# A change to a kernel

A Trainium2 kernel in raw Bass. Each change is traced through the code before it is run; then its result is given, and at the end why.

## The inputs

From the reference program:

~~~python
kernel_name = 'mk_macaron_d1_jaxref_r8_f5e803'
_drawn_inputs = setup_inputs
def setup_inputs(seed: int=0):
    np.random.seed(seed)
    _w = jnp.asarray
    def _L0_attn_setup():
        import jax, jax.numpy as jnp
        import numpy as np
        NUM_HEADS = 16
        EPS = float(jnp.finfo(jnp.float32).eps)
        def rms_norm(x, w):
            ms = jnp.mean(x * x, axis=-1, keepdims=True)
            return x * jax.lax.rsqrt(ms + EPS) * w
        key = jax.random.key(seed)
        k = jax.random.split(key, 5)
        B, N, D = (4, 256, 128)
        Dh = D // NUM_HEADS
        return {'x': jax.random.normal(k[0], (B, N, D), dtype=jnp.float32), 'Wq': jax.random.normal(k[1], (D, D), dtype=jnp.float32) * 0.02, 'Wk': jax.random.normal(k[2], (D, D), dtype=jnp.float32) * 0.02, 'Wv': jax.random.normal(k[3], (D, D), dtype=jnp.float32) * 0.02, 'Wo': jax.random.normal(k[4], (D, D), dtype=jnp.float32) * 0.02, 'qn_w': jnp.ones((Dh,), dtype=jnp.float32), 'kn_w': jnp.ones((Dh,), dtype=jnp.float32)}
    _L0_attn_in = _L0_attn_setup()
    def _L0_ffn_setup():
        import jax, jax.numpy as jnp
        import numpy as np
        K = 2
        key = jax.random.key(seed)
        ks = jax.random.split(key, 7)
        B, S, D, E = (2, 256, 128, 8)
        H = 4 * D
        sd = 1.0 / np.sqrt(D)
        sh = 1.0 / np.sqrt(H)
        return {'x': jax.random.normal(ks[0], (B, S, D), jnp.float32), 'Wr': jax.random.normal(ks[1], (D, E), jnp.float32) * sd, 'br': jax.random.normal(ks[2], (E,), jnp.float32) * sd, 'W1': jax.random.normal(ks[3], (E, D, H), jnp.float32) * sd, 'b1': jax.random.normal(ks[4], (E, H), jnp.float32) * sd, 'W2': jax.random.normal(ks[5], (E, H, D), jnp.float32) * sh, 'b2': jax.random.normal(ks[6], (E, D), jnp.float32) * sh}
    _L0_ffn_in = _L0_ffn_setup()
    _d = {'L0_attn_x': _L0_attn_in['x'], 'L0_attn_Wq': _L0_attn_in['Wq'], 'L0_attn_Wk': _L0_attn_in['Wk'], 'L0_attn_Wv': _L0_attn_in['Wv'], 'L0_attn_Wo': _L0_attn_in['Wo'], 'L0_attn_qn_w': _L0_attn_in['qn_w'], 'L0_attn_kn_w': _L0_attn_in['kn_w'], 'L0_ffn_Wr': _L0_ffn_in['Wr'], 'L0_ffn_br': _L0_ffn_in['br'], 'L0_ffn_W1': _L0_ffn_in['W1'], 'L0_ffn_b1': _L0_ffn_in['b1'], 'L0_ffn_W2': _L0_ffn_in['W2'], 'L0_ffn_b2': _L0_ffn_in['b2']}
    _x0 = _d['L0_attn_x']
    _d['L0_attn_x'] = jax.random.normal(jax.random.fold_in(jax.random.key(seed), 1), (4, 1024, 128), dtype=_x0.dtype)
    del _x0
    return _d
def setup_inputs(seed=0):
    import zlib
    import numpy as np
    out = dict(_drawn_inputs(seed))
    spreads = {'L0_attn_qn_w': (1.0, 0.6), 'L0_attn_kn_w': (1.0, 0.6)}
    factors = {'L0_attn_Wq': 5.068, 'L0_attn_Wk': 4.381, 'L0_attn_Wv': 3.987, 'L0_attn_Wo': 4.207}
    for name, (base, spread) in spreads.items():
        noise = np.random.default_rng([zlib.crc32(name.encode()), seed]).standard_normal(out[name].shape)
        drawn = base * np.exp(spread * noise) if base else spread * noise
        out[name] = jnp.asarray(drawn.astype(out[name].dtype))
    for name, factor in factors.items():
        out[name] = (out[name] * factor).astype(out[name].dtype)
    return out
~~~

## The kernel

This version passes the check below. Parts that the changes do not touch are left out, as marked.

~~~python
from contextlib import ExitStack
import concourse.bass as bass
from concourse import mybir
F32 = mybir.dt.float32
F16 = mybir.dt.float16
I32 = mybir.dt.int32
ALU = mybir.AluOpType
ACT = mybir.ActivationFunctionType
AX = mybir.AxisListType
P = 128
BATCH, N, D = 4, 1024, 128
E, HID = 8, 512
HC = HID // P
TILES = BATCH * N // P
SIZES = ((4, 8, 8, 12), (16, 8, 8))
GROUPS = max(len(sizes) for sizes in SIZES)
PIECES = 3
GT = max(max(sizes) for sizes in SIZES)
ST = 256
SUB = ST // P
FULL = 2 * TILES * P // ST
NST = FULL + E - 1
ENDS = tuple(tuple(max(0, 2 * sum(sizes[:g + 1]) * P // ST - (E - 1)) for g in range(len(sizes) - 1)) + (NST,)
             for sizes in SIZES)
LEVELS = ((8, 16), (16, 24))
CAP = BATCH * N + ST
ROWS = E * CAP + (NST - FULL) * ST
DUMMY = E * CAP // ST - FULL
# ... lines 29 to 40 left out
XD = D + 2
NOROW = 1 << 20
BIG = 3e38
class Group:
    def __init__(self, f, g):
        self.f, self.g, self.ph = f, g, len(SIZES[0]) * f + g
# ... lines 47 to 50 left out
        self.plan = PIECES * f + self.pieces
# ... lines 52 to 55 left out
        self.quads = range((f * TILES + self.start) // 4, (f * TILES + self.start + self.tiles) // 4)
        self.cols = slice(self.start, self.start + self.tiles)
        self.scattered = 16 * 2 * sum(SIZES[i][g] for i in range(f + 1))
        self.at = self.start if f == 0 and g < 2 else 0
STAGE = [[Group(f, g) for g in range(len(SIZES[f]))] for f in range(2)]
FIRST, SECOND = STAGE
PHASES = FIRST + SECOND
def whole(f, t):
# ... lines 64 to 66 left out
    if t < far:
        return 2 * far * P // ST + E - 1 + max(0, STAGE[f][-1].start - far)
# ... lines 69 to 71 left out
HEADS = 16
DH = D // HEADS
SCALE = DH ** -0.5
EPS_RMS = 1.1920928955078125e-07
BT = N // P
QUADS = HEADS // 4
SLOTS = 4
KROWS = SLOTS * DH
# ... lines 80 to 82 left out
VW = 16
# ... lines 84 to 90 left out
class Plan:
    def __init__(self, blocks, bank, after=None, apart=()):
        self.blocks = blocks
        keys = list(after.event) if after else []
        self.bank = dict(after.bank) if after else {}
        keys += [(kind, n) for block in blocks for kind, n, step in block if step is not None]
        self.event = {key: i for i, key in enumerate(keys)}
        for i, key in enumerate(keys):
            self.bank.setdefault(key, bank(i, *key))
        self.apart = {key: i + 1 for i, key in enumerate(key for key in keys if key in apart)}
        self.emptied = {key: i + 1 for i, key in enumerate(key for key in keys if key not in apart)}
        self.former = {}
        last = {}
        for key in keys:
            self.former[key] = last.get(self.bank[key])
            last[self.bank[key]] = key
def turned(t):
    return [("turn_qk", t, 0)]
def project(b):
    items = []
# ... lines 111 to 121 stand in the diff
def combines(tiles):
    return [("combine", t, None) for t in tiles]
def norm(q, kind="norm"):
    return [(kind, (q, part), None) for part in range(4)]
def rsqrt_of(first, last):
    return [("rsqrt", (first, last, part), None) for part in range(4)]
def first_batch():
    blocks = [combines(range(4)), norm(0)]
    blocks.append(combines((4, 5)) + [("turn_x", 0, 0), ("qkv", 0, 1)])
    blocks.append(combines((6, 7)) + [("qkv", 1, 0), ("turn_x", 2, 1), ("sums", 0, None), ("sums", 1, None)])
    blocks.append(norm(1) + [("qkv", 2, 0), ("qkv", 3, 1)])
    blocks.append([("turn_x", 4, 0), ("sums", 2, None), ("sums", 3, None), ("qkv", 4, 1)])
    blocks.append([("qkv", 5, 0), ("turn_x", 6, 1), ("sums", 4, None), ("sums", 5, None)])
    blocks.append([("qkv", 6, 0), ("qkv", 7, 1), ("sums", 6, None), ("sums", 7, None)])
    blocks.append(rsqrt_of(0, BT) + [("split", 0, None)])
    blocks.append([("split", 1, None), ("turn_qk", 0, 0), ("turn_qk", 1, 1)])
    blocks.append([("split", 2, None), ("turn_qk", 2, 1), ("split", 3, None)])
    blocks.append([("turn_qk", 3, 0), ("split", 4, None), ("turn_qk", 4, 1)])
    return [[] for _ in range(NST - len(blocks))] + blocks
def pick(ph):
    return [("pick", (ph, k), None) for k in range(2)]
def routing(ph):
    quads = PHASES[ph].quads
    items = [("r_turn", quads[0], 0)]
    for q in quads:
        items += [("r_turn", q + 1, 0)] * (q + 1 in quads) + [("router", q, 0)]
    return items + pick(ph) + [("count", ph, 0), ("place", ph, None)]
def fast_plan():
    plan = [[]]
    r, A, B = SECOND[0].quads[0], SECOND[0].ph, SECOND[1].ph
# ... lines 152 to 155 left out
    for K in range(NB + 4):
# ... lines 157 to 203 left out
        if K == 21:
            items.append(("router", r, 7))
        if K == 22:
            items.append(("r_turn", r + 1, 7))
        if K == 23:
            items = items[:1] + [("router", r + 1, 1)] + items[1:]
        if K == 24:
            items = items[:1] + [("r_turn", r + 2, 1)] + items[1:2] + [("router", r + 2, 3)] + items[2:]
        if K == 25:
            items = items[:1] + [("r_turn", r + 3, 1)] + items[1:2] + [("router", r + 3, 3)] + items[2:3] + pick(A)[:1] + items[3:] + pick(A)[1:]
            items += [("count", A, 7), ("place", A, None)]
        if K == 27:
            items.append(("plan", A, None))
        if K == 28:
            items.append(("r_turn", r + 4, 7))
        if K == 29:
            items = items[:2] + [("assign", A, None), ("router", r + 4, 3)] + items[2:] + [("r_turn", r + 5, 6)]
        if K == 30:
            items = items[:1] + [("router", r + 5, 1)] + items[1:2] + pick(B)[:1] + items[2:] + pick(B)[1:]
            items += [("count", B, 7), ("place", B, None)]
        if K >= NB:
            n = K - 4
            turn_o = [(kind, m, 0) for kind, m, _ in turn_o]
            items = evac + turn_o + [("turn_a", n, 0)] * (K == NB) + [("turn_a", n + 1, 0)] * (n + 1 < NB) + [("wo", n, 0)]
        steps = [step for _, _, step in items if step is not None]
        assert steps == sorted(steps), (K, items)
        plan.append(items)
    return plan
def general_plan():
    plan = []
    for b in range(BATCH):
# ... lines 235 to 241 left out
        for G in SECOND[:2]:
            if b == (G.start + G.tiles) // BT:
                items += [x for n in G.quads for x in norm(n - TILES // 4, "rnorm")] + routing(G.ph)
                if G is SECOND[0]:
                    items += [("plan", G.ph, None), ("assign", G.ph, None)]
        plan.append(items)
    plan[-1] += norm(SECOND[2].quads[0] - TILES // 4, "rnorm")
    return plan
def routes():
    def turn(quads):
        return [("r_turn", n, 0) for n in quads]
    def router(quads):
        return [("router", n, 0) for n in quads]
    def places(G):
        return [("count", G.ph, 0), ("place", G.ph, None)]
# ... lines 257 to 269 stand in the diff
               places(SECOND[2]), plan(SECOND[2])[:1], [], plan(SECOND[2])[1:], [],
               [("gates", SECOND[0].ph, None), ("gates", SECOND[1].ph, None)], [], [], [], [("gates", SECOND[2].ph, None)]]]
    for f in range(2):
        beside[f] += [[] for _ in range(NST - len(beside[f]))]
    for t in range(CLOSED):
        beside[1][29 + t // 3 if t < 16 else 35 + (t - 16) // 2].append(("close", t, None))
    return blocks + beside[0] + beside[1], beside, ahead
PREFIX = Plan(first_batch(), lambda i, kind, n: 7)
FAST = Plan(fast_plan(), lambda i, kind, n: 6 + i % 2 if kind in ("turn_a", "wo") and n >= NB - 4 else 7, PREFIX)
GENERAL = Plan(general_plan(), lambda i, kind, n: 6 + i % 2, PREFIX)
_blocks, BESIDE, _ahead = routes()
STARTING = sum(step is not None for block in _blocks[:_ahead] for _, _, step in block)
TURNS = [("r_turn", n) for n in range(TILES // 4)]
ROUTES = Plan(_blocks, lambda i, kind, n: 7 if i >= STARTING else i % 4, apart=TURNS)
class Link:
    def __init__(self, eng, sem, at=0):
        self.eng, self.sem, self.at = eng, sem, at
# ... lines 287 to 290 left out
def build(nc, x_in, wq, wk, wv, wo, qn, kn, wr, br, w1, b1, w2, b2, out):
    xs_dram = nc.dram_tensor("sorted_x", [ROWS, XD], F32).ap()
    y_dram = nc.dram_tensor("chosen_y", [2 * TILES * P, D], F32).ap()
    with ExitStack() as ctx:
        def sb(name, shape, dt=F32):
            return ctx.enter_context(nc.sbuf_tensor(name, shape, dt))
        def sem(name):
            return ctx.enter_context(nc.semaphore(name))
        psum = ctx.enter_context(nc.psum_tensor("psum", [P, 8, 512], F32))
        bank = [psum[:, i, :] for i in range(8)]
        ident = sb("ident", [P, P])
        ones = sb("ones", [P, P])
        before = sb("before", [P, P])
# ... lines 304 to 312 left out
        zeros = sb("zeros", [P, SUB, XD])
# ... lines 314 to 321 left out
        w_rows = sb("w_rows", [P, 4, D])
        w8 = sb("w8", [P, 3, DH])
        ident_h = sb("ident_h", [P, P], F16)
        wview = [w[:, :].rearrange("p (e s) -> p e s", e=E) for w in weights]
        X = sb("X", [P, TILES, D])
# ... lines 327 to 356 left out
        gate = [sb(f"gate{k}", [P, TILES]) for k in range(2)]
# ... lines 358 to 381 left out
        xst = carve([P, 2, ST])
        wbuf = carve([P, 2, WSTEP])
        hid = carve([P, 2, HC, ST])
        yt = carve([P, 2, ST])
# ... lines 386 to 397 left out
        V = sb("V", [P, 2, BT, HEADS, VW])
# ... lines 399 to 401 left out
        ss = sb("ss", [P, BT, 2 * HEADS])
        rs = sb("rs", [P, BT, 2 * HEADS])
        rst = sb("rst", [P, BT, 2 * HEADS])
        qh = sb("qh", [P, 2, 2 * D])
        stack = sb("stack", [P, 2, 2, HEADS, SLOTS, DH], F16)
# ... lines 407 to 421 left out
        g_v = arena[:, 2624:2624 + BT * 4 * VW].rearrange("p (c r v) -> p c r v", c=BT, r=4)
# ... lines 423 to 447 left out
        w_turned = sem("w_turned")
        w_copied = sem("w_copied")
        a_loaded = sem("a_loaded")
        w_again = sem("w_again")
        x_loaded = [sem(f"x_loaded{g}") for g in range(TILES // 4)]
        r_loaded = sem("r_loaded")
        w_loaded = sem("w_loaded")
        b_loaded = sem("b_loaded")
        spare_in = sem("spare_in")
# ... lines 457 to 462 stand in the diff
        bias_in = sem("bias_in")
        xn_ready = sem("xn_ready")
        scaled = sem("scaled")
        xn_act = sem("xn_act")
        turns_read = sem("turns_read")
        diff_ready = sem("diff_ready")
        gate_exp = sem("gate_exp")
        r_full = sem("r_full")
        r_read = sem("r_read")
        picks = sem("picks")
        routed = sem("routed")
        scattered = [sem(f"scattered{g}") for g in range(GROUPS)]
# ... lines 475 to 490 left out
        def full(pl):
            return r_full if pl is ROUTES else aux_full
        def freed(pl, key):
            if key in pl.apart:
                return turns_read, pl.apart[key]
            return (r_read if pl is ROUTES else aux_read), pl.emptied[key]
        def turned_rows(n):
            if any(n in G.quads for G in SECOND[:2]):
                return own[:, 4 * (n % 2):4 * (n % 2) + 4, :].rearrange("p s d -> p (s d)")
            return xt[:, n % 2, :]
        block = ctx.enter_context(nc.Block())
# ... lines 502 to 508 left out
        @block.sync
        def _(sp):
# ... lines 511 to 522 left out
            sp.dma_start(br_sb[:, :], br.rearrange("(a e) -> a e", a=1).to_broadcast([P, E])).then_inc(r_loaded, 16)
            sp.wait_ge(consts, 1)
# ... lines 525 to 528 left out
            for i, w in enumerate((wq, wk, wv, wo)):
                sp.dma_start(w_rows[:, i, :], w).then_inc(a_loaded, 16)
            for i, w in enumerate((qn, kn)):
                sp.dma_start(w8[:, i, :], w.rearrange("(a d) -> a d", a=1).to_broadcast([P, DH]))\
                    .then_inc(a_loaded, 16)
            load_weights(0, w_loaded)
            def part(dram, at):
                return dram[bass.ds(at, ST), :].rearrange("(j p) d -> p j d", p=P)
            blank = zeros[:, :, :]
            for i in range(NST - FULL):
                sp.dma_start(part(xs_dram, E * CAP + i * ST), blank).then_inc(spare_in, 16)
            def experts(f):
                def load(n):
                    N = f * NST + n
                    for G in STAGE[f]:
                        if n == G.first:
                            if G.pieces:
                                sp.wait_ge(planned, G.plan)
                            sp.wait_ge(scattered[G.g], G.scattered)
# ... lines 548 to 552 left out
                    at = sp.value_load(r_at[0:1, n:n + 1], min_val=0, max_val=ROWS - ST)
# ... lines 554 to 564 left out
                def blank_ends():
                    sp.wait_ge(planned, STAGE[f][-1].plan)
                    for e in range(E):
                        at = sp.value_load(fill_at[0:1, e:e + 1], min_val=0, max_val=E * CAP - ST)
# ... lines 569 to 597 left out
        @block.gpsimd
        def _(pool):
            link = Link(pool, pool_link)
            link(pool.memset(zeros[:, :, :], 0.0))
            pool.memset(zeros[:, :, D], float(NOROW)).then_inc(consts, 1)
            link(pool.memset(ident[:, :], 0.0))
            pool.affine_select(out=ident[:, :], in_=ident[:, :], compare_op=ALU.not_equal, fill=1.0, base=0,
                               pattern=[[-1, P]], channel_multiplier=1).then_inc(consts, 1)
            link(pool.memset(before[:, :], 0.0))
            pool.affine_select(out=before[:, :], in_=before[:, :], compare_op=ALU.is_ge, fill=1.0, base=0,
                               pattern=[[-1, P]], channel_multiplier=1).then_inc(consts, 1)
            pool.iota(erow_i[:, :], pattern=[[-1, E]], base=E, channel_multiplier=0)
            pool.iota(ecap_i[:, :], pattern=[[CAP, E]], base=0, channel_multiplier=0)
            pool.iota(etile_i[:, :], pattern=[[0, PIECES], [CAP // ST, E]], base=0, channel_multiplier=0)
# ... lines 612 to 620 left out
            pool.memset(ones[:, :], 1.0).then_inc(consts, 1)
            def scatter(G):
                pool.wait_ge(routed, G.ph + 1)
                for i in range(G.start, G.start + G.tiles):
                    for k in range(2):
                        pool.indirect_dma_start(xs_dram, bass.IndirectOffsetOnAxis(ap=dest[:, k, i:i + 1], axis=0),
                                                XN[:, i, :], None).then_inc(scattered[G.g], 16)
            def send(f, n):
                N = f * NST + n
# ... lines 630 to 639 left out
            def normalise(t, alink):
                heads = qh[:, t % 2, :].rearrange("p (h d) -> p h d", d=DH)
                keys = heads[:, HEADS:, :]
# ... lines 643 to 645 left out
                alink(pool.tensor_tensor(heads, qk[:, t % BT, :].rearrange("p (h d) -> p h d", d=DH),
                                         rs[:, t % BT, :].unsqueeze(2).to_broadcast([P, 2 * HEADS, DH]), ALU.mult))
                pool.tensor_tensor(keys, keys, w8[:, 2, :].unsqueeze(1).to_broadcast([P, HEADS, DH]), ALU.mult)\
                    .then_inc(normalised, 1)
            def beside(items, pl, alink):
                for kind, n, _ in items:
                    if kind == "sums":
                        square(pl, n)
                    elif kind == "split":
                        normalise(n, alink)
                    elif kind == "place":
                        scatter(PHASES[n])
# ... lines 658 to 665 stand in the diff
            for n, items in enumerate(PREFIX.blocks):
                if items:
                    for sent in range(sent, sent_by(n)):
                        send(0, sent)
                    sent = sent_by(n)
                    beside(items, PREFIX, link)
            for n in range(sent, NST):
                send(0, n)
            branch(pool, lambda pl: attend(pl, Link(pool, pool_alink)))
            for n in range(SOON):
                send(1, n)
            scatter(SECOND[2])
            for n in range(SOON, NST):
                send(1, n)
        @block.vector
        def _(dve):
# ... lines 682 to 693 left out
            def layer_norm(tiles, ready, link=link, parts=range(4)):
                n = len(tiles)
                if 0 in parts:
                    for i, t in enumerate(tiles):
                        last = dve.bn_stats(stats[:, i, :], X[:, t, :])
                    link(last)
                    for i in range(n):
                        last = dve.bn_aggr(mv[:, i, :], stats[:, i, :])
                    link(last)
# ... lines 703 to 710 left out
            def wide(ap):
                return ap.unsqueeze(2).to_broadcast([P, ap.shape[1], E])
            def norm_routed(f, tiles, link, parts=range(4)):
                if f and 0 in parts:
                    for G in FIRST:
                        dve.wait_ge(scattered[G.g], 32 * G.tiles)
                layer_norm(tiles, xn_ready, link, parts)
            def pick(ph, k, link):
                G = PHASES[ph]
                n = G.tiles
                s = s2[:, 0:n, :] if k else sc[:, G.at:G.at + n, :]
                e = eq[:, 0, 0:n, :]
                link(dve.tensor_reduce(mx[k][:, 0:n], s, AX.X, ALU.max))
                link(dve.tensor_tensor(e, s, wide(mx[k][:, 0:n]), ALU.is_equal))
                link(dve.tensor_tensor(e, e, erow[:, :].unsqueeze(1).to_broadcast([P, n, E]), ALU.mult))
                first = fst[:, 0:n] if k else XN[:, G.cols, D + 1]
                link(dve.tensor_reduce(first, e, AX.X, ALU.max))
                link(dve.tensor_tensor(oh[:, k, 0:n, :], e, wide(first), ALU.is_equal))
                if k == 0:
                    link(dve.scalar_tensor_tensor(out=s2[:, 0:n, :], in0=oh[:, 0, 0:n, :], scalar=-BIG,
                                                  in1=s, op0=ALU.mult, op1=ALU.add))
                if k == 0:
                    return
                dve.tensor_tensor(both[:, 0:n, :], oh[:, 0, 0:n, :], oh[:, 1, 0:n, :], ALU.add).then_inc(picks, 1)
                dve.tensor_tensor(diff[:, G.g, 0:n], mx[1][:, 0:n], mx[0][:, 0:n], ALU.subtract)\
                    .then_inc(diff_ready, 1)
            def gates(G):
                n = G.tiles
                dve.wait_ge(gate_exp, G.ph + 1)
                link(dve.tensor_scalar(den[:, 0:n], e2[:, G.g, 0:n], 1.0, None, ALU.add))
                link(dve.reciprocal(den[:, 0:n], den[:, 0:n]))
                link(dve.tensor_scalar(gate[0][:, G.cols], den[:, 0:n], 0.5, None, ALU.mult))
                link(dve.tensor_tensor(gate[1][:, G.cols], gate[0][:, G.cols], e2[:, G.g, 0:n], ALU.mult))
# ... lines 744 to 750 left out
            def place_rows(ph, link):
                G = PHASES[ph]
# ... lines 753 to 756 left out
                link(dve.tensor_tensor(eq[:, :, 0:n, :], oh[:, :, 0:n, :],
                                       place[:, 0:n, :].unsqueeze(1).to_broadcast([P, 2, n, E]), ALU.mult))
                link(dve.tensor_reduce(dst_f[:, :, 0:n], eq[:, :, 0:n, :], AX.X, ALU.add))
                dve.tensor_copy(dest[:, :, G.cols], dst_f[:, :, 0:n]).then_inc(routed, 1)
# ... lines 761 to 765 left out
            def plan_tiles(ph, link):
                G = PHASES[ph]
# ... lines 768 to 770 left out
                else:
                    dve.tensor_scalar(bound_i[:, 0:J - 1, :], known[:, 0:J - 1, :], float(ST - 1), None, ALU.add)
                link(dve.tensor_scalar(bound_i[:, J - 1, :], known[:, 2 + G.g, :], float(ST - 1 if G.final else 0),
                                       None, ALU.add))
                link(dve.tensor_scalar(bound_i[:, 0:J, :], bound_i[:, 0:J, :], ST.bit_length() - 1, None,
                                       ALU.logical_shift_right))
                link(dve.tensor_copy(bound[:, 1:J + 1, :], bound_i[:, 0:J, :]))
                if J > 1:
                    for limit, op in ((J, ALU.min), (0, ALU.max)):
                        link(dve.tensor_tensor(bound[:, 1:J, :], bound[:, 1:J, :],
                                               bound[:, limit, :].unsqueeze(1).to_broadcast([P, J - 1, E]), op))
# ... lines 782 to 800 left out
            def assign(ph, link):
                G = PHASES[ph]
# ... lines 803 to 805 left out
                link(dve.tensor_tensor(over[:, 0:n, 0:W],
                                       ends[:, src, PAD:PAD + W].unsqueeze(1).to_broadcast([P, n, W]),
                                       pos[:, 0:n].unsqueeze(2).to_broadcast([P, n, W]), ALU.is_le))
                link(dve.tensor_tensor(prod[:, 0:n, 0:W], over[:, 0:n, 0:W],
                                       step_t[:, 0:W].unsqueeze(1).to_broadcast([P, n, W]), ALU.mult))
                link(dve.tensor_reduce(acc[:, 0:n], prod[:, 0:n, 0:W], AX.X, ALU.add))
                link(dve.tensor_tensor(acc[:, 0:n], acc[:, 0:n], pos[:, 0:n], ALU.add))
                link(dve.tensor_scalar(acc[:, 0:n], acc[:, 0:n], coef[:, 0:1], float(ST), ALU.add, ALU.mult))
                link(dve.tensor_copy(r_at[:, at], acc[:, 0:n]))
                link(dve.tensor_tensor(prod[:, 0:n, 0:W], over[:, 0:n, 0:W],
                                       estep[:, 0:W].unsqueeze(1).to_broadcast([P, n, W]), ALU.mult))
# ... lines 817 to 819 left out
            def combine(f, t):
# ... lines 821 to 823 left out
                for k in range(2):
                    ins = dve.scalar_tensor_tensor(out=X[:, t, :], in0=chosen[f][:, at, k, :],
                                                   scalar=gate[k][:, t:t + 1], in1=X[:, t, :],
# ... lines 827 to 832 left out
            def experts(f):
                def turned(n):
                    N = f * NST + n
# ... lines 836 to 839 left out
                    dve.tensor_copy(xst[:, N % 2, :], bank[4][:, 0:ST]).then_inc(xst_full, 1)
                def rows(n):
                    N = f * NST + n
# ... lines 843 to 845 left out
                    dve.tensor_copy(ys[N % YSLOTS], bank[5][:, 0:ST].rearrange("p (j d) -> p j d", d=D))\
                        .then_inc(ys_full, 1)
                turned(0)
                for n in range(NST):
# ... lines 850 to 853 left out
                    aside(ROUTES, BESIDE[f][n], link)
                    if f == 0:
                        aside(PREFIX, PREFIX.blocks[n], link)
# ... lines 857 to 860 left out
            def evac_o(pl, K):
# ... lines 862 to 864 left out
                dve.tensor_copy(oT[:, K % 2, :], bank[6]).then_inc(ot_full, 1)
# ... lines 866 to 869 left out
            def sums(t):
                dve.wait_ge(squared, t + 1)
                dve.tensor_reduce(ss[:, t % BT, :], sq[:, t % 2, :].rearrange("p (h d) -> p h d", d=DH),
                                  AX.X, ALU.add).then_inc(summed, 1)
            def rsqrt_qk(first, last, part, alink):
                rows = slice(first % BT, first % BT + last - first)
                if part == 0:
                    dve.wait_ge(summed, last)
                    small = 4.0 ** -Q_POW
                    alink(dve.tensor_scalar(ss[:, rows, :], ss[:, rows, :], small / DH, small * EPS_RMS,
                                            ALU.mult, ALU.add))
                rsqrt(*(a[:, rows, :].rearrange("p t h -> p (t h)") for a in (rs, ss, rst)), alink, (part,))
                if part == 3:
                    dve.sem_inc(rs_ready, last - first)
            def split(pl, t, alink):
# ... lines 885 to 888 left out
                whole = qh[:, u, :].rearrange("p (a h d) -> p a h d", a=2, d=DH)
                def twice(ap):
                    return ap.unsqueeze(2).to_broadcast([P, HEADS, 2, DH])
# ... lines 892 to 897 left out
            def empty(pl, kind, n, link):
                if (kind, n) in pl.apart:
                    return
                src = bank[pl.bank[kind, n]]
# ... lines 902 to 904 left out
                elif kind == "qkv":
                    dve.tensor_copy(qk[:, n % BT, :], src[:, 0:2 * D])
                    ins = dve.tensor_copy(V[:, n // BT % 2, n % BT, :, 0:DH],
                                          src[:, 2 * D:3 * D].rearrange("p (h d) -> p h d", d=DH))
# ... lines 909 to 913 left out
                elif kind == "turn_o":
                    half, g = divmod(n, 4)
                    v = src.rearrange("p (t j r) -> p t j r", t=4, j=4)
                    alink(dve.reciprocal(osum[:, :, :], v[:, :, :, DH]))
                    ins = dve.tensor_tensor(
                        att[:, half % 2, :, g * 4 * DH:(g + 1) * 4 * DH].rearrange("p t (j d) -> p t j d", d=DH),
                        v[:, :, :, 0:DH], osum[:, :, :].unsqueeze(3).to_broadcast([P, 4, 4, DH]), ALU.mult)
# ... lines 921 to 924 left out
                elif kind == "r_turn":
                    if ("router", n - 2) in pl.event:
                        dve.wait_ge(full(pl), pl.event["router", n - 2] + 1)
                    ins = dve.tensor_copy(turned_rows(n), src)
                elif kind == "router":
                    G = next(G for G in PHASES if n in G.quads)
                    at = G.at + 4 * (n - G.quads[0])
                    ins = dve.tensor_tensor(sc[:, at:at + 4, :],
                                            src[:, 0:4 * E].rearrange("p (t e) -> p t e", e=E),
                                            br_sb[:, :].unsqueeze(1).to_broadcast([P, 4, E]), ALU.add)
                    if n == G.quads[-1]:
# ... lines 936 to 950 left out
            def general(pl, b):
                links, base = 13, alink.at
                dve.wait_ge(aux_read, pl.event["turn_qk", (b + 1) * BT - 1] + 1)
                with dve.Fori(0, QUADS) as quad:
                    with dve.Fori(0, BT) as i:
                        turn = quad * BT + i
                        at = (turn + b * QUADS * BT) * 4
                        alink.at = turn * links + base
                        dve.tensor_copy(g_k, kT[b % 2][:, bass.ds(quad, 1), :].rearrange("p a n -> p (a n)"))
                        for r in range(4):
                            dve.tensor_copy(g_v[:, :, r, :],
                                            V[:, b % 2, :, bass.ds(quad * 4 + r, 1), :].rearrange("p c a v -> p c (a v)"))
# ... lines 963 to 965 left out
                        for r in range(4):
# ... lines 967 to 973 left out
                            alink(dve.reciprocal(osum[:, 0, 0:1], bank[4][:, DH:DH + 1]))
                            alink(dve.tensor_scalar(
                                att8[:, bass.ds(i, 1), bass.ds(quad * (4 * DH) + r * DH, DH)]
                                .rearrange("p a n -> p (a n)"),
                                bank[4][:, 0:DH], osum[:, 0, 0:1], None, ALU.mult))
                alink.at = base + QUADS * BT * links
                dve.sem_inc(g_done, 1)
            def aside(pl, items, link):
                for kind, n, step in items:
                    if step is not None:
                        empty(pl, kind, n, link)
                    elif kind == "evac_o":
                        evac_o(pl, n)
                    elif kind == "norm":
                        norm(*n, link)
                    elif kind == "sums":
                        sums(n)
                    elif kind == "rsqrt":
                        rsqrt_qk(*n, link)
                    elif kind == "split":
                        split(pl, n, link)
                    elif kind == "general":
                        general(pl, n)
                    elif kind == "combine":
                        combine(0, n)
                    elif kind == "rnorm":
                        q, part = n
                        if part == 0 and ("wo", 4 * q + 3) in pl.event:
                            dve.wait_ge(aux_read, pl.event["wo", 4 * q + 3] + 1)
                        norm_routed(1, range(4 * q, 4 * (q + 1)), link, (part,))
                    elif kind == "pick":
                        pick(*n, link)
                    elif kind == "place":
                        place_rows(n, link)
                    elif kind == "plan":
                        plan_tiles(n, link)
                    elif kind == "assign":
                        assign(n, link)
                    elif kind == "gates":
                        gates(PHASES[n])
                    elif kind == "close":
                        combine(1, n)
            def attend(pl):
                alink.at = 0
                dve.wait_ge(w_full, NST)
                for items in pl.blocks:
                    aside(pl, items, alink)
                dve.wait_ge(aux_read, len(pl.event))
                dve.sem_inc(attended, 1)
            dve.memset(bank[6], 0.0)
            for buf in (run, ends):
                dve.memset(buf[:, :, 0:PAD], 0.0)
            def constants():
                dve.tensor_copy(ident_h[:, :], ident[:, :])
# ... lines 1028 to 1031 left out
                dve.tensor_scalar(unbounded[:, :], reach[:, :], MAX_BOUND / DH, None, ALU.is_gt).then_inc(bounded, 1)
# ... lines 1033 to 1040 left out
                dve.tensor_copy(w_qkv[:, :], bank[6][:, 0:3 * D])
                dve.tensor_copy(w_o[:, :], bank[6][:, 3 * D:4 * D]).then_inc(w_copied, 1)
            def look(first, last):
                for t in range(first, last):
# ... lines 1045 to 1048 left out
            def scales(first, last):
                at = slice(first, last)
                for t in range(first, last):
                    ins = dve.bn_aggr(mv[:, t, :], stats[:, t, :])
                link(ins)
                link(dve.tensor_scalar(rin[:, at], mv[:, at, 1], EPS_LN, None, ALU.add))
                rsqrt(rout[:, at], rin[:, at], rtmp[:, at])
                dve.scalar_tensor_tensor(out=shift[:, at], in0=mv[:, at, 0], scalar=-1.0, in1=rout[:, at],
                                         op0=ALU.mult, op1=ALU.mult).then_inc(scaled, 1)
            def apply(tiles):
                for t in tiles:
# ... lines 1060 to 1090 stand in the diff
            place_biases(1)
            experts(1)
            for t in range(CLOSED, TILES):
                combine(1, t)
        @block.scalar
        def _(act):
            def gate(G):
                act.wait_ge(diff_ready, G.ph + 1)
                act.activation(e2[:, G.g, 0:G.tiles], diff[:, G.g, 0:G.tiles], ACT.Exp).then_inc(gate_exp, 1)
            def experts(f):
                def fetch(n):
                    N = f * NST + n
                    for G in STAGE[f]:
                        if n == G.first and G.pieces:
                            act.wait_ge(planned, G.plan)
# ... lines 1106 to 1108 left out
                    act.activation(wbuf[:, N % 2, 0:WUSED], weights[f][:, bass.ds(at, WUSED)], ACT.Copy)\
                        .then_inc(w_full, 1)
                fetch(0)
                for n in range(NST):
                    N = f * NST + n
                    for c in range(HC):
                        act.wait_ge(h_full, N * HC + c + 1)
                        act.activation(hid[:, N % 2, c, :], bank[c][:, 0:ST], ACT.Relu,
                                       bias=wbuf[:, N % 2, B1_AT + c:B1_AT + c + 1]).then_inc(relu_done, 1)
# ... lines 1118 to 1120 left out
                    act.activation(yt[:, N % 2, :], bank[6][:, 0:ST], ACT.Identity,
                                   bias=wbuf[:, N % 2, B2_AT:B2_AT + 1]).then_inc(yt_full, 1)
                    if (f, n) in GATES:
                        gate(PHASES[GATES[f, n]])
            def attend(pl):
                if pl is GENERAL:
                    with act.Fori(0, NB * 2 * BT) as n:
                        act.wait_ge(g_maxed, n + 1)
                        act.activation(g_p, psum[:, 0:2, :].rearrange("p b n -> p (b n)"), ACT.Exp,
                                       bias=g_max, scale=g_scale[:, 0:1]).then_inc(g_exp, 1)
# ... lines 1131 to 1139 left out
                    act.activation(probs[:, u % PSLOTS, :], psum[:, at:at + 2, :].rearrange("p b n -> p (b n)"),
                                   ACT.Exp, scale=UNSCALE).then_inc(exp_done, 1)
            def apply(first, last):
                for t in ACT_NORM:
                    if first <= t < last:
                        act.activation(XN[:, t, 0:D], X[:, t, :], ACT.Identity, bias=shift[:, t:t + 1],
                                       scale=rout[:, t:t + 1]).then_inc(xn_act, 1)
            def empty_turn(n):
                act.wait_ge(r_full, ROUTES.event["r_turn", n] + 1)
# ... lines 1149 to 1154 stand in the diff
            act.wait_ge(scaled, 2)
            apply(4, 12)
            empty_turn(1)
            empty_turn(2)
            act.wait_ge(scaled, 3)
            apply(12, 20)
            empty_turn(3)
            empty_turn(4)
            apply(20, 28)
            empty_turn(5)
            empty_turn(6)
            apply(28, 32)
# ... lines 1167 to 1174 stand in the diff
            for G in SECOND[:2]:
                gate(G)
            experts(1)
        @block.tensor
        def _(pe):
            def experts(f):
                def turn(n):
                    N = f * NST + n
                    pe.wait_ge(xs_in[N % XSLOTS], 16 * (N // XSLOTS + 1))
                    if N:
                        pe.wait_ge(xst_full, N)
                    for j in range(SUB):
                        mm = pe.transpose(bank[4][:, j * P:(j + 1) * P], xs[:, N % XSLOTS, j, 0:D], ident[:, :])
                    mm.then_inc(xs_turned, 1)
                def back(n):
                    N = f * NST + n
# ... lines 1191 to 1193 left out
                    for j in range(SUB):
                        mm = pe.transpose(bank[5][:, j * P:(j + 1) * P], yt[:, N % 2, j * P:(j + 1) * P],
                                          ident[:, :])
                    mm.then_inc(o_full, 1)
                turn(0)
                for n in range(NST):
                    N = f * NST + n
                    if n + 1 < NST:
                        turn(n + 1)
                    pe.wait_ge(xst_full, N + 1)
                    pe.wait_ge(w_full, N + 1)
                    for c in range(HC):
                        pe.matmul(bank[c][:, 0:ST], wbuf[:, N % 2, c * P:(c + 1) * P], xst[:, N % 2, :],
# ... lines 1207 to 1213 left out
                    fills(ROUTES, BESIDE[f][n])
                    if f == 0:
                        fills(PREFIX, PREFIX.blocks[n], 0)
                    for c in range(HC):
                        pe.wait_ge(relu_done, N * HC + c + 1)
                        mm = pe.matmul(bank[6][:, 0:ST], wbuf[:, N % 2, W2_AT + c * D:W2_AT + (c + 1) * D],
                                       hid[:, N % 2, c, :], start=(c == 0), stop=(c == HC - 1))
                    mm.then_inc(y_full, 1)
                    if f == 0:
                        fills(PREFIX, PREFIX.blocks[n], 1)
                back(NST - 1)
            def fill(pl, kind, n):
                former = pl.former[kind, n]
                dst = bank[pl.bank[kind, n]]
                if former is not None:
                    pe.wait_ge(*freed(pl, former))
                if kind == "turn_x":
                    for j in range(2):
                        pe.wait_ge(xnorm, n + j + 1)
                        mm = pe.transpose(dst[:, j * P:(j + 1) * P], XN[:, n + j, 0:D], ident[:, :])
# ... lines 1234 to 1243 left out
                elif kind == "turn_o":
                    pe.wait_ge(ot_full, n + 1)
                    for j in range(4):
                        mm = pe.transpose(dst[:, j * P:(j + 1) * P], oT[:, n % 2, j * P:(j + 1) * P], ident[:, :])
                elif kind == "turn_a":
# ... lines 1249 to 1252 left out
                    mm = pe.transpose(dst[:, 0:P], att8[:, n % 8, :], ident[:, :])
# ... lines 1254 to 1256 left out
                elif kind == "r_turn":
                    for j in range(4):
                        t = 4 * n + j
                        if t >= TILES:
                            pe.wait_ge(xn_ready, t - TILES + len(DVE_NORM) + 1)
                        elif t in DVE_NORM:
                            pe.wait_ge(xn_ready, DVE_NORM.index(t) + 1)
                        else:
                            pe.wait_ge(xn_act, ACT_NORM.index(t) + 1)
                        mm = pe.transpose(dst[:, j * P:(j + 1) * P], XN[:, (4 * n + j) % TILES, 0:D], ident[:, :])
                elif kind == "router":
# ... lines 1268 to 1272 left out
                elif kind == "count":
                    pe.wait_ge(picks, n + 1)
# ... lines 1275 to 1279 left out
            def scores(K, c):
# ... lines 1281 to 1287 left out
                for j in range(4):
                    rows = slice(j * KROWS, (j + 1) * KROWS)
                    to = 2 * ((2 * s + j // 2) % RING) + j % 2
                    mm = pe.matmul(bank[to], kT[b % 2][rows, g, c * P:(c + 1) * P],
# ... lines 1292 to 1294 left out
            def values(K, c):
# ... lines 1296 to 1300 left out
                for j in range(4):
                    u = 2 * c + j // 2
                    mm = pe.matmul(bank[6][32 * j:32 * j + VW, :], V[:, b % 2, c, 4 * g + j, :],
# ... lines 1304 to 1306 left out
            def fills(pl, block, at=None):
                for kind, n, step in block:
                    if step is not None and (at is None or step == at):
                        fill(pl, kind, n)
            def general(b):
                with pe.Fori(0, QUADS * BT) as i:
                    turn = i + b * QUADS * BT
                    pe.wait_ge(g_ready, turn + 1)
                    for r in range(4):
                        n = turn * 4 + (r + 1)
                        rows = slice(r * KROWS, (r + 1) * KROWS)
                        for h in range(2):
                            mm = pe.matmul(bank[h], g_q[rows, :], g_k[rows, h * 512:(h + 1) * 512],
# ... lines 1320 to 1322 left out
                        for c in range(BT):
                            mm = pe.transpose(bank[2 + c // 4][:, c % 4 * P:(c % 4 + 1) * P],
                                              g_p[:, c * P:(c + 1) * P], ident[:, :])
                        mm.then_inc(g_turned, 1)
                        pe.wait_ge(g_copied, n)
                        for c in range(BT):
                            mm = pe.matmul(bank[4][:, 0:VW], g_pt[:, c * P:(c + 1) * P], g_v[:, c, r, :],
                                           start=(c == 0), stop=(c == BT - 1))
                        mm.then_inc(g_out, 1)
            def attend(pl):
                if pl is GENERAL:
                    for items in pl.blocks:
# ... lines 1335 to 1340 left out
                fills(pl, pl.blocks[0])
                LAG = 2
                for K in range(NB):
# ... lines 1344 to 1346 left out
                    for c in range(BT):
                        if K == 0:
                            pe.wait_ge(aux_read, pl.event["turn_qk", max(c, EARLY - 1)] + 1)
                        scores(K, c)
                        s = BT * K + c - LAG
                        if s >= 0:
                            values(s // BT, s % BT)
                        fills(pl, pl.blocks[K + 1], c)
                    if K == NB - 1:
                        for c in range(BT - LAG, BT):
                            values(K, c)
                for K in range(NB, NB + 4):
# ... lines 1359 to 1365 stand in the diff
                mm = pe.transpose(bank[6][:, i * D:(i + 1) * D], w_rows[:, i, :], ident[:, :])
            mm.then_inc(w_turned, 1)
# ... lines 1368 to 1376 stand in the diff
                pe.matmul(bank[7][:, 0:P], ident[:, :], ident[:, :], start=True, stop=True)
            branch(pe, attend)
            experts(1)
_INS = ['L0_attn_x', 'L0_attn_Wq', 'L0_attn_Wk', 'L0_attn_Wv', 'L0_attn_Wo', 'L0_attn_qn_w', 'L0_attn_kn_w',
        'L0_ffn_Wr', 'L0_ffn_br', 'L0_ffn_W1', 'L0_ffn_b1', 'L0_ffn_W2', 'L0_ffn_b2']
def kernel(**inputs):
    import numpy as _np
    import concourse.bacc as _bacc
    from concourse import mybir as _mybir
    from concourse.bass_utils import run_bass_kernel_spmd as _run
# ... lines 1387 to 1396 left out
~~~

## The check

Each version is built for the chip and then run in the instruction-level simulator with its race detector on. The run must end, and the outputs must be finite and agree with the reference within bounds. A version can fail by a data race, a semaphore race, a deadlock, NaN or inf, wrong values, a read of memory that it has not written, or a refusal by the build. The simulator fills memory that was never written with NaN and refuses most reads of bytes that still belong to an earlier tile.

## Change 1, to the kernel above

~~~diff
--- before.py
+++ after.py
@@ -111,11 +111,11 @@
     for t in range(b * BT, (b + 1) * BT, 2):
         items += [("turn_x", t, 0), ("qkv", t, 0), ("qkv", t + 1, 0), ("sums", t, None), ("sums", t + 1, None)]
     return items + rsqrt_of(b * BT, (b + 1) * BT)
-GATES = {(0, 3): FIRST[3].ph, (1, 12): SECOND[2].ph}
+GATES = {(0, 0): FIRST[0].ph, (0, 1): FIRST[1].ph, (0, 2): FIRST[2].ph, (0, 3): FIRST[3].ph, (1, 12): SECOND[2].ph}
 SOON = 4
 CLOSED = 24
 EARLY = 5
-DVE_NORM = (0, 1, 4, 5, 6, 7)
+DVE_NORM = (0, 1, 10, 11)
 ACT_NORM = tuple(t for t in range(TILES) if t not in DVE_NORM)
 def sent_by(n):
     return min(n - 1, (4 * n - 49) * 2 // 5)
@@ -257,13 +257,13 @@
     def plan(G):
         return [("plan", G.ph, None), ("assign", G.ph, None)]
     A, B, C, last = FIRST
-    blocks = [turn(A.quads) + router(A.quads) + turn(B.quads) + pick(A.ph), router(B.quads), places(A) + pick(B.ph), places(B),
-              plan(B), turn(C.quads) + router(C.quads) + pick(C.ph) + places(C) + turn(last.quads[:2]) + router(last.quads[:1])
-              + turn(last.quads[2:]) + router(last.quads[1:]) + plan(C)]
+    blocks = [turn(A.quads) + router(A.quads) + turn(B.quads[:1]) + pick(A.ph), places(A),
+              turn(B.quads[1:]) + router(B.quads), pick(B.ph), places(B), plan(B),
+              turn(C.quads) + router(C.quads) + pick(C.ph) + places(C),
+              turn(last.quads[:2]) + router(last.quads[:1]) + turn(last.quads[2:]) + router(last.quads[1:]) + pick(last.ph)]
     ahead = len(blocks)
     r = SECOND[2].quads[0]
-    picks = pick(last.ph)
-    beside = [[picks[:1], picks[1:] + places(last)[:1], places(last)[1:], [], plan(last)[:1], plan(last)[1:], [],
+    beside = [[places(last), plan(C)[:1], plan(C)[1:], [], plan(last)[:1], plan(last)[1:], [],
                [("gates", 0, None), ("gates", 1, None)], [("gates", 2, None), ("gates", 3, None)]],
               [[("r_turn", r, 0)] + norm(7, "rnorm"), [("plan", SECOND[1].ph, None), ("router", r, 0)],
                [("r_turn", r + 1, 0), ("assign", SECOND[1].ph, None)], [("router", r + 1, 0)], pick(SECOND[2].ph),
@@ -457,6 +457,7 @@
         ends_in = sem("ends_in")
         planned = sem("planned")
         consts = sem("consts")
+        padded = sem("padded")
         pool_link = sem("pool_link")
         dve_link = sem("dve_link")
         bias_t = sem("bias_t")
@@ -658,8 +659,6 @@
             def attend(pl, alink):
                 for items in pl.blocks:
                     beside(items, pl, alink)
-            link(pool.memset(V[:, :, :, :, :], 0.0))
-            pool.memset(V[:, :, :, :, DH:DH + 1], 1.0).then_inc(consts, 1)
             for G in FIRST:
                 scatter(G)
             sent = 0
@@ -1060,31 +1059,32 @@
                     dve.tensor_scalar(XN[:, t, 0:D], X[:, t, :], mv[:, t, 0:1], rout[:, t:t + 1],
                                       ALU.subtract, ALU.mult).then_inc(xn_ready, 1)
             one, two = FIRST[0].tiles, FIRST[0].tiles + FIRST[1].tiles
-            first_pick, second_scores, second_pick, second_place, first_plan, others = ROUTES.blocks[:6]
             look(0, one)
             scales(0, one)
             apply(t for t in DVE_NORM if t < one)
             look(one, two)
             scales(one, two)
-            apply(t for t in DVE_NORM if t >= one)
             dve.wait_ge(consts, 4)
             dve.wait_ge(r_loaded, 16 * 2)
-            aside(ROUTES, first_pick, link)
+            aside(ROUTES, ROUTES.blocks[0], link)
+            apply(t for t in DVE_NORM if t >= one)
+            aside(ROUTES, ROUTES.blocks[1], link)
             look(two, 16)
-            aside(ROUTES, second_scores, link)
-            aside(ROUTES, second_pick, link)
+            aside(ROUTES, ROUTES.blocks[2], link)
+            aside(ROUTES, ROUTES.blocks[3], link)
             look(16, 22)
-            aside(ROUTES, second_place, link)
+            aside(ROUTES, ROUTES.blocks[4], link)
             look(22, TILES)
             scales(two, TILES)
-            aside(ROUTES, first_plan, link)
+            aside(ROUTES, ROUTES.blocks[5], link)
             constants()
-            aside(ROUTES, others, link)
-            dve.wait_ge(xn_act, len(ACT_NORM))
-            dve.wait_ge(consts, 5)
+            aside(ROUTES, ROUTES.blocks[6], link)
             dve.wait_ge(bias_t, 1)
             link(dve.tensor_copy(bias_cols[:, :], bank[7][:, 0:E * (HC + 1)]))
             place_biases(0)
+            aside(ROUTES, ROUTES.blocks[7], link)
+            dve.wait_ge(xn_act, len(ACT_NORM))
+            dve.wait_ge(padded, 2 * 2)
             experts(0)
             branch(dve, attend)
             dve.wait_ge(w_again, 16 * (1 + E))
@@ -1149,6 +1149,13 @@
                 if n >= 2:
                     act.wait_ge(r_full, ROUTES.event["router", n - 2] + 1)
                 act.activation(turned_rows(n), bank[ROUTES.bank["r_turn", n]], ACT.Copy).then_inc(turns_read, 1)
+            act.wait_ge(consts, 1)
+            for b in range(2):
+                pads = V[:, b, :, :, :].rearrange("p c h v -> p (c h) v")
+                act.activation(pads[:, :, DH + 1:], zeros[:, 0, 0:VW - DH - 1].unsqueeze(1).to_broadcast([P, BT * HEADS, VW - DH - 1]),
+                               ACT.Copy).then_inc(padded, 1)
+                act.activation(pads[:, :, DH:DH + 1], zeros[:, 0, 0:1].unsqueeze(1).to_broadcast([P, BT * HEADS, 1]),
+                               ACT.Copy, bias=1.0).then_inc(padded, 1)
             act.wait_ge(scaled, 1)
             apply(0, 4)
             empty_turn(0)
@@ -1167,8 +1174,6 @@
             empty_turn(7)
             act.wait_ge(w_loaded, 16 * LOADS_W)
             act.wait_ge(bias_in, 1)
-            for G in FIRST[:3]:
-                gate(G)
             experts(0)
             branch(act, attend)
             act.wait_ge(bias_in, 2)
@@ -1359,7 +1364,7 @@
                     fills(pl, pl.blocks[K + 1])
             pe.wait_ge(consts, 4)
             pe.wait_ge(r_loaded, 16 * 2)
-            for block in ROUTES.blocks[:4]:
+            for block in ROUTES.blocks[:5]:
                 fills(ROUTES, block)
             pe.wait_ge(a_loaded, 16 * 6)
             for i in range(4):
@@ -1368,9 +1373,16 @@
             pe.wait_ge(b_loaded, 32)
             pe.transpose(bank[7][:, 0:E * HC + E], bias_rows[:, :], ident[0:E * HC + E, 0:E * HC + E])\
                 .then_inc(bias_t, 1)
-            for block in ROUTES.blocks[4:6]:
+            for block in ROUTES.blocks[5:8]:
                 fills(ROUTES, block)
             pe.wait_ge(w_copied, 1)
+            warm = w_rows[:, 0:2, :].rearrange("p a d -> p (a d)")
+            pe.wait_ge(routed, FIRST[2].ph + 1)
+            for _ in range(4):
+                pe.matmul(bank[6][:, 0:ST], ident[:, :], warm, start=True, stop=True)
+            pe.wait_ge(scattered[1], FIRST[1].scattered)
+            for _ in range(3):
+                pe.matmul(bank[6][:, 0:ST], ident[:, :], warm, start=True, stop=True)
             experts(0)
             pe.wait_ge(aux_read, len(PREFIX.event))
             for _ in range(8):
~~~

### Trace

**Step 1. The hunks in order.**
- H1: `GATES` gains (0,0), (0,1), (0,2). `DVE_NORM` goes from (0,1,4,5,6,7) to (0,1,10,11), which also changes `ACT_NORM`, `xn_ready` and `xn_act`.
- H2: ROUTES blocks are regrouped into eight. `pick(last)` moves into block 7, `places(last)` into beside step 0, and `plan(C)` into steps 1 and 2. Banks 0 to 3 are renumbered.
- H3: new semaphore `padded`.
- H4: Pool's two V memsets and the fifth `consts` increment are removed.
- H5: DVE startup order changes. The `consts` 5 wait becomes `padded` 4, and the `xn_act` wait moves after the last block.
- H6: ACT writes V's padding from `zeros`.
- H7: ACT's three gates before `experts(0)` are removed.
- H8, H9: PE ranges become [:5] and [5:8]. Seven warm matmuls into bank 6 follow waits on `routed` and `scattered[1]`.

**Step 2. Gates.** Could ACT wait for a difference that needs ACT first? `gate(G)` waits `diff_ready >= G.ph + 1`, so 1, 2, 3, 4 at n = 0, 1, 2, 3. All four increments come from picks in blocks 0, 3, 6, 7, before DVE enters `experts(0)`. DVE's `gates` stand in beside steps 7 and 8, and `gate_exp` is incremented in the order 1 to 4. `diff` and `e2` are indexed by `G.g`, and stage 0 has four distinct groups. Nothing circular arises.

**Step 3. Normalisation split.** `ACT_NORM` is 2..9, 12..31, 28 entries.
- Quad 0 waits `xn_ready` 2 and `xn_act` 2.
- Quad 1 (tiles 4 to 7) waits `xn_act` up to 6, from `apply(4, 12)` after `scaled` 2.
- Quad 2 waits `xn_act` 8 for tiles 8 and 9, and `xn_ready` 3 and 4 for tiles 10 and 11. DVE writes those between blocks 0 and 1.

Does block 0 need tiles 10 or 11? It holds r_turn 0, router 0, r_turn 1 and pick A only. `turn(B.quads[1:])`, quad 2, is in block 2. Later-stage waits use `len(DVE_NORM)`, so they follow the new length.

**Step 4. ROUTES banks and events.** The order is: 0 r_turn0 b0, 1 router0 b1, 2 r_turn1 b2, 3 countA b3, 4 r_turn2 b0, 5 router1 b1, 6 router2 b2, 7 countB b3, 8 r_turn3 b0, 9 r_turn4 b1, 10 router3 b2, 11 router4 b3, 12 countC b0, 13 r_turn5 b1, 14 r_turn6 b2, 15 router5 b3, 16 r_turn7 b0, 17 router6 b1, 18 router7 b2. `STARTING` is 19, so count(last), event 19, uses bank 7.

First trip: r_turn2 reuses bank 0 after r_turn0 through `turns_read` 1. Middle: r_turn4 reuses bank 1 after router1 through `r_read`. Last: router7 reuses bank 2 after r_turn6 through `turns_read` 7. DVE empties the non-apart keys in this order and ACT empties turns 0 to 7, so both counts identify the right reader.

**Step 5. Turned-row buffers and scores.** ACT waits for router n-2 before writing `xt[:, n % 2]`. Turn 2 needs event 1, turn 3 event 5, turn 7 event 15. Each precedes the turn being emptied, so no cycle forms.

`sc` holds A in 0:4 and B in 4:12, while C starts at 0 and last at 0. Router 3 overwrites columns only after picks A and B, and router 5 only after pick C, all in DVE order with links. `oh` and `both` are rewritten by pick B after `places(A)`, by pick C after `places(B)`, and by pick last after `places(C)`. Each count was already waited for when its bank was emptied. They survive from block 7 until step 0's placement.

**Step 6. Startup cycle across PE and DVE.** PE fills blocks 0 to 4, then makes `w_turned` and `bias_t`. DVE reaches `constants()` after blocks 0 to 5, and block 5, `plan(B)`, has no PE item. Count B needs picks 2, given by block 3. DVE then does block 6, takes the bias from bank 7, and does block 7. PE has issued the bias transpose before blocks 6 and 7. All of these advance.

Bank 7: can count(last) overwrite bias columns still being read? It waits `picks >= 4`, and that increment comes after the linked bias copy on DVE. This closes the overlap.

Banks 0 to 3 entering experts: PE waits `xst_full`, incremented after the linked picks, so routers have been read. r_turn7's bank was read by ACT before router7 could proceed.

**Step 7. Delayed plan(C).** The step bounds are 0, 5, 13, 39: C starts at 5, last at 13. Planning C finishes at DVE beside step 2 and last's at step 5. SP's load 5 and ACT's fetch 5 wait for `planned`, whose order B, C, last is unchanged. DVE needs only early loads to reach step 2, so there is no deadlock.

Could `places(last)` alter what plan C reads? The visible group count is `known[:, 2 + G.g, :]`, separate for C and last. Entries 0 and 1 come from left-out lines. The clamp between `bound[J]` and `bound[0]`, and levels 8 and 16 in stage 0, fit absolute prefixes ending inside B and C, but their writer is left out. This remains a modest risk.

**Step 8. V padding.** `pads` is [P,128,16]. The first write covers 9:16, seven columns, from `zeros[:, 0, 0:7]`, and the second column 8 from `zeros[:, 0, 0:1]` plus 1.0. `NOROW` is in column 128, so it is not read. `consts` 1 follows both memsets, the first through `link`. Two trips give four `padded` increments, matching `2 * 2`.

Columns 0:8 lose their memset. The qkv evacuation writes `V[..., 0:DH]` for every tile before its batch's attention. PE's read of the padding is ordered through DVE's wait on `padded` and later `aux_read` values. The Trainium skill's ScalarE page allows immediate scale and bias and defines the result as func(scale*in + bias), so Copy of zero with bias 1.0 gives 1. That a Copy takes the immediate is the operand question left, and the skill mentions separate Copy operand handling without limits.

**Step 9. Removed waits.** `consts` 5 guarded V, and visible waits otherwise ask for at most 4. The `xn_act` 28 wait still precedes `experts(0)`, where `combine` rewrites X. The code between now writes bias columns and routing scratch. XN column D+1 of pick last is disjoint from ACT's 0:D.

**Step 10. Warm matmuls.** `warm` is [P,256] fp32 from rows loaded under `a_loaded` 96. The output is 1 KiB per partition, within bank 6. `w_copied` orders DVE's last read of bank 6 before them, and ACT reads bank 6 only after `y_full`. `routed >= 3` comes from block 6. `scattered[1] >= 256` is 8 tiles × 2 × 16, the full total, so no partial DMA count is trusted. Pool scatters A and B without needing PE's expert work. The experts' y matmul uses `start=(c == 0)`, which per the skill's PSUM page clears the bits and overwrites, so warm values vanish.

**Step 11. Weighing.** No visible fault survives. The riskiest new access is ACT's writing of V, closed by `dve.wait_ge(padded, 2 * 2)` before DVE enters the experts. Residual doubts are hidden `known` writers and the biased Copy. The forecast is that the version passes.

Verdict before the run: it passes the check (chance of passing: 84 in 100).

### Result

The version passed the check. It also gave the right result on a Trainium2 chip.

## Why change 1 passed

A near version failed with a semaphore race:

~~~text
SemaphoreRace: PE (I-12486) waits for semaphore $159 scattered1 >= 224, which can be met by Pool (I-1706) (incremented it to 16), Pool (I-1709) (incremented it to 32), Pool (I-1712) (incremented it to 48), Pool (I-1715) (incremented it to 64), Pool (I-1718) (incremented it to 80), Pool (I-1721) (incremented it to 96), Pool (I-1724) (incremented it to 112), Pool (I-1727) (incremented it to 128), Pool (I-1730) (incremented it to 144), Pool (I-1733) (incremented it to 160), Pool (I-1736) (incremented it to 176), Pool (I-1739) (incremented it to 192), Pool (I-1742) (incremented it to 208), Pool (I-1745) (incremented it to 224) and also by Pool (I-1712) (incremented it to 48), Pool (I-1715) (incr [cut]
~~~

From that version to this one:

~~~diff
--- before.py
+++ after.py
@@ -1377,7 +1377,11 @@
                 fills(ROUTES, block)
             pe.wait_ge(w_copied, 1)
-            pe.wait_ge(scattered[1], FIRST[1].scattered - 32)
-            for _ in range(5):
-                pe.matmul(bank[6][:, 0:ST], ident[:, :], w_rows[:, 0:2, :].rearrange("p a d -> p (a d)"), start=True, stop=True)
+            warm = w_rows[:, 0:2, :].rearrange("p a d -> p (a d)")
+            pe.wait_ge(routed, FIRST[2].ph + 1)
+            for _ in range(4):
+                pe.matmul(bank[6][:, 0:ST], ident[:, :], warm, start=True, stop=True)
+            pe.wait_ge(scattered[1], FIRST[1].scattered)
+            for _ in range(3):
+                pe.matmul(bank[6][:, 0:ST], ident[:, :], warm, start=True, stop=True)
             experts(0)
             pe.wait_ge(aux_read, len(PREFIX.event))
~~~

The easiest place to break was PE's new wait on a DMA count. `FIRST[1].scattered` is 16 × 2 × 8 = 256: `scatter` issues 16 indirect DMAs for that group, each adding 16 to `scattered[1]`. The passing line `pe.wait_ge(scattered[1], FIRST[1].scattered)` needs every one of them, so only one set of increments can meet it.

The near version waited for `FIRST[1].scattered - 32`, which is 224, or 14 of 16 DMAs. The message gives one set of 14, I-1706 to I-1745, and a second that begins at I-1712. That second list is cut; likely it omits I-1706 and I-1709 and takes the last two DMAs instead. The rule that different increments may not meet one wait comes from the message. The DMA page supports it: completion is not FIFO per issuing engine, and nothing orders DMAs across the 16 engines.

The earlier part of the delay now comes from `pe.wait_ge(routed, FIRST[2].ph + 1)`, value 3. DVE alone increments `routed` in the printed lines, once per placement, the third for group C in block 6. The second-stage scatters to `scattered[1]` need routing work that PE issues after this wait, so they cannot meet it early.

The warm matmuls leave nothing behind: `w_copied` precedes them, and the experts' first matmul into bank 6 has `start=(c == 0)`.

The trace in hindsight. Step 10 decided it: it recounted 8 tiles × 2 × 16 = 256 and saw that no partial DMA count is used. Step 11 ranked the V padding as riskiest, while the near run shows the scatter wait was the fragile spot.

The pass settles two doubts for this run: ScalarE Copy with `bias=1.0` was accepted and gave right output, and delaying `plan(C)` did not spoil the results. Step 7 left the writer of `known` entries 0 and 1 to left-out lines. Step 10's claim that ACT reads bank 6 only after `y_full` also rests on a left-out line.

To carry over. When a wait on a semaphore raised by several DMAs in flight that nothing orders against each other is added, check that its value is the full total of those DMAs, unless those it leaves out are ordered after the wait; a value short by some of them can be met by different sets, since DMA completion order is not issue order.
